# A change to a kernel

A Trainium2 kernel in raw Bass for eight cores. Each change is traced through the code before it is run; then its result is given, and at the end why.

## The inputs

From the reference program:

~~~python
kernel_name = 'mk_seq_preln_d1_jaxref_1024_152cb6'
def setup_inputs(seed: int = 0):
    np.random.seed(seed)
    _w = jnp.asarray
    def _L0_attn_setup():
        import jax, jax.numpy as jnp
        import numpy as np
        HEADS = 16
        DIM_HEAD = 64
        EPS = 1e-08
        key = jax.random.key(seed)
        ks = jax.random.split(key, 5)
        B, N, D = (2, 2048, 1024)
        inner = HEADS * DIM_HEAD
        return {'x': jax.random.normal(ks[0], (B, N, D), jnp.float32), 'Wq': jax.random.normal(ks[1], (D, inner), jnp.float32) * D ** (-0.5), 'Wkv': jax.random.normal(ks[2], (D, 2 * inner), jnp.float32) * D ** (-0.5), 'Wo': jax.random.normal(ks[3], (inner, D), jnp.float32) * inner ** (-0.5), 'bo': jax.random.normal(ks[4], (D,), jnp.float32) * 0.02}
    _L0_attn_in = _L0_attn_setup()
    def _L0_ffn_setup():
        import jax, jax.numpy as jnp
        import numpy as np
        B, S, D, H, E = (4, 2048, 1024, 2048, 8)
        key = jax.random.key(seed)
        ks = jax.random.split(key, 8)
        scale = 0.02
        return {'x': jax.random.normal(ks[0], (B, S, D), dtype=jnp.float32), 'Wr': jax.random.normal(ks[1], (D, E), dtype=jnp.float32) * scale, 'br': jnp.zeros((E,), dtype=jnp.float32), 'W1': jax.random.normal(ks[2], (E, D, H), dtype=jnp.float32) * scale, 'b1': jnp.zeros((E, H), dtype=jnp.float32), 'W2': jax.random.normal(ks[3], (E, H, D), dtype=jnp.float32) * scale, 'b2': jnp.zeros((E, D), dtype=jnp.float32)}
    _L0_ffn_in = _L0_ffn_setup()
    _d = {
        "L0_attn_x": _L0_attn_in["x"],
        "L0_attn_Wq": _L0_attn_in["Wq"],
        "L0_attn_Wkv": _L0_attn_in["Wkv"],
        "L0_attn_Wo": _L0_attn_in["Wo"],
        "L0_attn_bo": _L0_attn_in["bo"],
        "L0_ffn_Wr": _L0_ffn_in["Wr"],
        "L0_ffn_br": _L0_ffn_in["br"],
        "L0_ffn_W1": _L0_ffn_in["W1"],
        "L0_ffn_b1": _L0_ffn_in["b1"],
        "L0_ffn_W2": _L0_ffn_in["W2"],
        "L0_ffn_b2": _L0_ffn_in["b2"],
    }
    _x0 = _d["L0_attn_x"]
    _d["L0_attn_x"] = jax.random.normal(jax.random.fold_in(jax.random.key(seed), 1), (8, 4096, 1024), dtype=_x0.dtype)
    del _x0
    return _d
~~~

## The kernel

This version passes the check below. Parts that the changes do not touch are left out, as marked.

~~~python
import numpy as np
import ml_dtypes
import concourse.bass as bass
import concourse.mybir as mybir
from concourse.bass_utils import run_bass_kernel_spmd
from concourse.bass_core_rust import IndirectOffsetOnAxis
from contextlib import ExitStack
F32 = mybir.dt.float32
BF16 = mybir.dt.bfloat16
I32 = mybir.dt.int32
AF = mybir.ActivationFunctionType
ALU = mybir.AluOpType
AX = mybir.AxisListType
N, DM, NHEAD, DH, NE, HFF = 4096, 1024, 16, 64, 8, 2048
NT, NG = 32, 8
EPS_LN = 1e-5
# ... lines 17 to 25 stand in the diff
W1C, W2C = 4 * HFF + 16, 8 * DM + DM
PIECES = 4
XC = DM + DM // 2
SKIP = 16384.0
class Steps:
    def __init__(self, eng, sem):
        self.eng, self.sem, self.n = eng, sem, 0
    def done(self, inst):
        inst.then_inc(self.sem, 1)
        self.n += 1
    def wait(self):
        self.eng.wait_ge(self.sem, self.n)
class Room:
    def __init__(self, nc, base):
        self.nc, self.base, self.here = nc, base, 0
    def at(self, offset):
        self.here = offset
    def put(self, name, shape, dtype):
        size = 4 if dtype in (F32, I32) else 2
        for n in shape[1:]:
            size *= n
        t = self.nc.alloc_sbuf_tensor_at(name, shape, dtype, offset=self.base + self.here)
        self.here += (size + 31) // 32 * 32
        assert self.here <= 2 * ROOM, name
        return t
def table_columns():
    at, out = 0, {}
    for name, n in (("first", NE), ("place", NE), ("k128", NT), ("iota_b", 128), ("iota_a", NTL), ("start", NTL),
                    ("inner", NTL), ("part", 1), ("piece", NRUN * PIECES), ("tile1", NT)):
        out[name] = (at, at + n)
        at += n
    return out, at
TAB, TABC = table_columns()
ROOM = 101888
def build_program(debug=False):
# ... lines 61 to 66 left out
    x_in = din("x_in", [N, DM])
    wq = din("wq", [DM, DM])
    wkv = din("wkv", [DM, 2 * DM])
    wo = din("wo", [DM, DM])
    bo_b = din("bo_b", [128, DM])
    wr = din("wr", [DM, NE])
    br_b = din("br_b", [128, NE])
    w1 = din("w1", [NE, DM, HFF])
    b1_l = din("b1_l", [NE, 128, 16])
    w2 = din("w2", [NE, HFF, DM])
    b2_b = din("b2_b", [NE, 128, DM])
    tri_in = din("tri", [128, 2, 128], BF16)
    before_in = din("before", [128, 128], BF16)
    all1_in = din("all1", [128, 128], BF16)
    tab_in = din("tab", [128, TABC])
    ident_in = din("ident", [128, 128], BF16)
    y_out = nc.dram_tensor("y_out", [N, DM], F32, kind="ExternalOutput").ap()
    kv_hbm = dscr("kv_hbm", [8, 128, NG, KVC], BF16)
# ... lines 85 to 88 left out
    sem = lambda name: ctx.enter_context(nc.semaphore(name))
    sb = lambda *a: ctx.enter_context(nc.sbuf_tensor(*a))
    ident = sb("ident_s", [128, 128], BF16)
    tri = sb("tri_s", [128, 2, 128], BF16)
    before = sb("before_s", [128, 128], BF16)
    all1 = sb("all1_s", [128, 128], BF16)
    tab_sb = sb("tab_sb", [128, TABC], F32)
    tab = lambda name: tab_sb[:, TAB[name][0]:TAB[name][1]]
    bo_sb = sb("bo_sb", [128, DM], F32)
    br_sb = sb("br_sb", [128, NE], F32)
# ... lines 99 to 107 left out
    where = Room(nc, nc.sbuf_base - 2 * ROOM)
    where.at(0)
    wo_bf = where.put("wo_bf", [128, 8, DM], BF16)
    attn_tm = where.put("attn_tm", [128, RING, 4, 128], BF16)
    attn_fm = where.put("attn_fm", [128, 2, 8, 128], BF16)
    x2_sb = where.put("x2_sb", [128, 4, DM], F32)
    xn2_tm = where.put("xn2_tm", [128, 4, DM], BF16)
# ... lines 115 to 117 left out
    bn1_sb = where.put("bn1_sb", [128, 2, 12], F32)
    mv1_sb = where.put("mv1_sb", [128, 2, 2], F32)
    var1_sb = where.put("var1_sb", [128, 2], F32)
    rstd1_sb = where.put("rstd1_sb", [128, 2], F32)
    mr1_sb = where.put("mr1_sb", [128, 2], F32)
    bn2_sb = where.put("bn2_sb", [128, 4, 12], F32)
    mv2_sb = where.put("mv2_sb", [128, 4, 2], F32)
    var2_sb = where.put("var2_sb", [128, 4], F32)
    rstd2_sb = where.put("rstd2_sb", [128, 4], F32)
    mr2_sb = where.put("mr2_sb", [128, 4], F32)
    tail_end = where.here
    wkv_bf = where.put("wkv_bf", [128, 8, 2 * DM], BF16)
# ... lines 130 to 140 stand in the diff
    w1_odd = where.put("w1_odd", [128, W1C], F32)
    w2_odd = where.put("w2_odd", [128, W2C], F32)
    where.at(max(where.here, tail_end))
    w1_even = where.put("w1_even", [128, W1C], F32)
    w2_even = where.put("w2_even", [128, W2C], F32)
    xT_sb = where.put("xT_sb", [128, 2, 8, 128], BF16)
    h_buf = where.put("h_buf", [128, 2, 16, 128], BF16)
    routing_at = where.here
# ... lines 149 to 183 left out
    routing_end = where.here
    for i in range(3):
        rows[i] = where.put("row%d" % i, [128, XC], F32)
    where.at(routing_at)
    for i in range(3, NROW):
        rows[i] = where.put("row%d" % i, [128, XC], F32)
    y_tmp = where.put("y_tmp", [128, 2, DM], F32)
    assert where.here <= routing_end
    w1_run, w2_run = (w1_even, w1_odd), (w2_even, w2_odd)
    PS01 = ctx.enter_context(nc.psum_tensor("PS01", [128, 2, 2, 512], F32))
    PO = ctx.enter_context(nc.psum_tensor("PO", [128, 2, 4, 128], F32))
    PA = ctx.enter_context(nc.psum_tensor("PA", [128, 512], F32))
    PB = ctx.enter_context(nc.psum_tensor("PB", [128, 512], F32))
    BANK = (PA[:], PB[:])
    TURN = (PA[:].bitcast(BF16), PB[:].bitcast(BF16))
# ... lines 199 to 212 stand in the diff
    s_var1, s_rstd1, s_xn, s_ones = sem("s_var1"), sem("s_rstd1"), sem("s_xn"), sem("s_ones")
    s_f, s_fc = sem("s_f"), sem("s_fc")
    s_s, s_exp, s_msk, s_o, s_nrm = (sem("s_" + n) for n in ("s", "exp", "msk", "o", "nrm"))
    s_xbo = sem("s_xbo")
    s_var2, s_rstd2, s_xn2 = sem("s_var2"), sem("s_rstd2"), sem("s_xn2")
    s_sub, s_pe, s_hot, s_rk = (sem("s_" + n) for n in ("sub", "pe", "hot", "rk"))
    s_wix, s_idp, s_id, s_ids, s_gp, s_g, s_gs = (sem("s_" + n) for n in ("wix", "idp", "id", "ids", "gp", "g", "gs"))
    s_xp, s_xc, s_h1, s_h, s_y, s_ya, s_yb = (sem("s_" + n) for n in ("xp", "xc", "h1", "h", "y", "ya", "yb"))
    NS = NG * 8
# ... lines 222 to 239 stand in the diff
        for i in range(4):
            out += [("turn", t + i + 1, 0)] if i < 3 else []
            out += [("out", t + i, 0), ("out", t + i, 1)]
        route = [("turn2", t, 0)]
        for i in range(4):
            route += [("turn2", t + i + 1, 0)] if i < 3 else []
            route += [("route", t + i, 0)]
        return out, route
    fills, fill_no = [], {}
    def number(item):
        fill_no[item] = len(fills)
        fills.append(item)
# ... lines 252 to 271 stand in the diff
                here, room_left = first[item], per_unit + edge.get(first[item], 0)
            k = number(item)
            for i in range(8):
                while room_left <= 0 and here < n1 - 1:
                    here += 1
                    room_left += per_unit + edge.get(here, 0)
                n = here
                put(pe_at, n, k, i)
# ... lines 280 to 293 stand in the diff
                put(act_at, n + 2, "rstd2", a // 4)
                put(sp_at, n + 2, "x2", a // 4)
# ... lines 296 to 313 stand in the diff
            n += 1 if r == 0 else PIECES
            n += RUN - 1 if r < t // RUN else t % RUN
        return 16 * n
# ... lines 317 to 334 stand in the diff
        store_xn2(e, NG - 1)
        for i in range(NROW):
            e.wait_ge(s_out[i], 16 * (NTL // NROW))
    def transfer(e, what, a):
        if what == "x":
            load_x(e, a)
        elif what == "xb":
            load_xb(e, a)
        elif what == "x2":
            store_x2(e, a)
# ... lines 345 to 385 stand in the diff
                    ).then_inc(s_x2st, 16)
    def store_xn2(e, qc):
        e.wait_ge(s_xn2, 4 * (qc + 1))
        e.dma_start(row_hbm[qc * 512:(qc + 1) * 512, DM:XC].bitcast(BF16).rearrange("(t p) d -> p t d", p=128),
                    xn2_tm[:]).then_inc(s_xn2st, 16)
    def wait_stage_b(e):
        e.wait_ge(s_fc, len(fills))
        e.wait_ge(s_x2st, 16 * NG)
# ... lines 394 to 406 stand in the diff
            n = CONVERT_FROM + i * (CONVERT_TO - CONVERT_FROM) // (NE * 24)
            if n >= unit0[8 * qc + 8] - 8:
                add_bias(e, qc)
                qc += 1
            e.wait_ge(s_s, 2 * n)
            convert(e, i // 24, i % 24)
        for qc in range(qc, NG):
            add_bias(e, qc)
        for table, at, bias in ((w1_hbm, 4 * HFF, b1_l), (w2_hbm, 8 * DM, b2_b)):
            e.dma_start(table.rearrange("(e p) c -> p e c", p=128)[:, :, at:], bias.rearrange("e p c -> p e c")
# ... lines 417 to 419 left out
        e.wait_ge(s_x2st, 16 * NG)
        e.wait_ge(s_xn2st, 16 * NG)
# ... lines 422 to 430 left out
        for t in range(NTL):
# ... lines 432 to 444 left out
                wh, wb, ws = (w1_hbm, w1_run, s_w1) if j < 2 else (w2_hbm, w2_run, s_w2)
                for k in (j % 2 * 2, j % 2 * 2 + 1):
                    fetch_piece(e, wh, wb, r, k, ws)
            if t % RUN < RUN - 1:
                e.wait_ge(s_ya, 2 * (t + 1))
                fetch_changed(e, w2_hbm, w2_run, t + 1, s_w2, last_row)
            e.wait_ge(s_yb, 2 * (t + 1))
# ... lines 452 to 457 stand in the diff
            to, rows_in = w1_hbm[sl, i * HFF // 2:(i + 1) * HFF // 2], w1[ex, i * 128:(i + 1) * 128, :]
        else:
            i -= 8
            to, rows_in = w2_hbm[sl, i * DM // 2:(i + 1) * DM // 2], w2[ex, i * 128:(i + 1) * 128, :]
# ... lines 462 to 468 stand in the diff
        e.indirect_dma_start(rows[t % NROW][:], None, row_hbm, IndirectOffsetOnAxis(gidx[:, t:t + 1], 0)
                             ).then_inc(s_row[t % NROW], 16)
    def fetch_changed(e, src, dst, t, landing, last_row):
        par = t // RUN % 2
        e.indirect_dma_start(dst[par][:], None, src, IndirectOffsetOnAxis(widx[:, t:t + 1], 0),
                             bounds_check=last_row, oob_is_err=False).then_inc(landing[par], 16)
    def fetch_piece(e, src, dst, r, k, landing):
        c = src.shape[1] // PIECES
        e.indirect_dma_start(dst[r % 2][:, k * c:(k + 1) * c], None, src.rearrange("r (k c) -> (r k) c", k=PIECES),
                             IndirectOffsetOnAxis(pidx[:, r, k:k + 1], 0)).then_inc(landing[r % 2], 16)
    def tensor_prog(e):
        def fill(k, i):
            what, a, j = fills[k]
            if i == 0:
                if what == "xturn":
                    e.wait_ge(s_xn, a + 1)
                elif what == "v":
                    e.wait_ge(s_fc, fill_no["xturn", a, 0] + 1)
                elif what in ("k", "q"):
                    e.wait_ge(s_fc, fill_no["xturn", 4 * a + 3, 0] + 1)
                elif what == "turn":
                    e.wait_ge(s_nrm, 8 * (a // 4) + 8)
                elif what == "out":
                    e.wait_ge(s_fc, fill_no["turn", a, 0] + 1)
                elif what == "turn2":
# ... lines 494 to 511 stand in the diff
                m = e.matmul(bank, attn_fm[:, a % 2, i, :], wo_bf[:, i, j * 512:(j + 1) * 512],
                             start=i == 0, stop=i == 7)
            elif what == "turn2":
                m = e.transpose(turned, xn2_tm[:, a % 4, at], ident[:])
            elif what == "route":
# ... lines 517 to 558 stand in the diff
            if n < NU:
# ... lines 560 to 566 stand in the diff
            if n >= LAG:
                weighted(n - LAG)
        for part in TAIL:
            for k in part:
                for i in range(8):
                    fill(k, i)
        e.wait_ge(s_hot, 1)
        hot = hot_bf[:].rearrange("p e t -> p (e t)")
        e.matmul(RK[:, 0:NE * NT], before[:], hot, start=True, stop=True)
        e.matmul(RK[:, NE * NT:2 * NE * NT], all1[:], hot, start=True, stop=True).then_inc(s_rk, 1)
# ... lines 577 to 586 left out
        def turn_rows(t):
# ... lines 588 to 590 left out
            xn = rows[t % NROW][:, DM:XC].bitcast(BF16)
            for dc in range(8):
                i = e.transpose(TURN[0][:, dc * 128:(dc + 1) * 128],
                                xn[:, dc * 128:(dc + 1) * 128], ident[:])
            i.then_inc(s_xp, 1)
        turn_rows(0)
        for t in range(NTL):
            par = t // RUN % 2
            w1_t = w1_run[par][:, 0:4 * HFF].bitcast(BF16).rearrange("p (c h) -> p c h", h=HFF)
            w2_t = w2_run[par][:, 0:8 * DM].bitcast(BF16).rearrange("p (c d) -> p c d", d=DM)
            e.wait_ge(s_xc, t + 1)
            e.wait_ge(s_w1[par], landed(t))
            for hc in range(16):
                if t and hc % 4 == 0:
                    e.wait_ge(s_h, 16 * (t - 1) + hc + 4)
                for dc in range(8):
                    i = e.matmul(H1[hc // 4][:, hc % 4 * 128:(hc % 4 + 1) * 128], w1_t[:, dc, hc * 128:(hc + 1) * 128],
                                 xT_sb[:, t % 2, dc, :], start=dc == 0, stop=dc == 7)
# ... lines 609 to 612 left out
            e.wait_ge(s_w2[par], landed(t))
            if t == 0:
                e.wait_ge(s_gs, 1)
            for half in range(2):
                if t:
                    e.wait_ge(s_ya, 2 * (t - 1) + half + 1)
                for hc in range(16):
                    if half == 0 and hc % 4 == 0:
                        e.wait_ge(s_h, 16 * t + hc + 4)
                    i = e.matmul(PV[half], h_buf[:, t % 2, hc, :], w2_t[:, hc, half * 512:(half + 1) * 512],
                                 start=hc == 0, stop=hc == 15)
# ... lines 624 to 635 stand in the diff
            own.wait()
            e.tensor_scalar_add(var1_sb[:], mv1_sb[:, :, 1], EPS_LN).then_inc(s_var1, 1)
        def norm1(p):
# ... lines 639 to 677 stand in the diff
                e.tensor_copy(xn2_fm[:, a % 2], turned).then_inc(s_fc, 1)
            elif what == "out":
                sl = slice(j * 512, (j + 1) * 512)
                e.wait_ge(s_xbo, a + 1)
                e.tensor_add(x2_sb[:, a % 4, sl], bank, x2_sb[:, a % 4, sl]).then_inc(s_fc, 1)
                e.wait_ge(s_fc, k + 1)
                own.done(e.bn_stats(bn2_sb[:, a % 4, j * 6:j * 6 + 6], x2_sb[:, a % 4, sl]))
                if j:
# ... lines 686 to 691 stand in the diff
            e.tensor_scalar_add(var2_sb[:], mv2_sb[:, :, 1], EPS_LN).then_inc(s_var2, 1)
        def norm2(t):
            qc, qt = t // 4, t % 4
            if qt == 0:
                e.wait_ge(s_rstd2, qc + 1)
                own.done(e.scalar_tensor_tensor(mr2_sb[:], mv2_sb[:, :, 0], -1.0, rstd2_sb[:], ALU.mult, ALU.mult))
                own.wait()
                if qc:
                    e.wait_ge(s_xn2st, 16 * qc)
            e.tensor_scalar(xn2_tm[:, qt, :], x2_sb[:, qt, :], rstd2_sb[:, qt:qt + 1], mr2_sb[:, qt:qt + 1],
                            ALU.mult, ALU.add).then_inc(s_xn2, 1)
        def masks(n):
            u, kb, d = units[n]
            e.wait_ge(s_exp, n + 1)
            p = pT_sb[:, n % NPT, :, d * 128:(d + 1) * 128]
            e.tensor_mul(p, p, tri[:]).then_inc(s_msk, 1)
        def normalize(u):
            e.wait_ge(s_o, unit0[u + 1])
            den = o_den[:].rearrange("p (h q) -> p h q", h=2)
            own.done(e.tensor_scalar_add(den, PO[:, :, :, 64], EPS_ATT))
            own.wait()
            own.done(e.reciprocal(o_rec[:], o_den[:]))
            own.wait()
            if u >= RING:
                e.wait_ge(s_f, fill_no["turn", 4 * ((u - RING) // 8) + 3, 0] + 1)
# ... lines 717 to 734 stand in the diff
            if n < NU and on_diagonal(n):
                masks(n)
            for what, a in dve_at.get(n, ()):
                if what == "take":
                    take(a)
                elif what == "stat1":
                    stat1(a)
                elif what == "norm1":
                    norm1(a)
                elif what == "var2":
                    var2()
                elif what == "norm2":
# ... lines 747 to 760 left out
        own.done(e.scalar_tensor_tensor(cand_sb[:], sub_sb[:], 0.0,
                                        tab("first").unsqueeze(1).to_broadcast([128, NT, NE]),
# ... lines 763 to 823 left out
        e.tensor_scalar(planes[:, :, 1, :], onehot_a[:], tab("part"), None, ALU.mult).then_inc(s_idp, 1)
# ... lines 825 to 833 left out
        own.done(e.tensor_scalar(trow_sb[:], texp_sb[:, 1:NTL + 1], 128.0, tab("part"), ALU.mult, ALU.add))
# ... lines 835 to 875 left out
        for t in range(NTL):
            if t + 1 < NTL:
                copy_rows(t + 1)
            par = t // RUN % 2
            e.wait_ge(s_w2[par], landed(t))
            b2 = w2_run[par][:, 8 * DM:W2C]
            x2 = rows[t % NROW][:, 0:DM]
            for half in range(2):
                sl = slice(half * 512, (half + 1) * 512)
                e.wait_ge(s_y, 2 * t + half + 1)
                e.tensor_add(y_tmp[:, t % 2, sl], PV[half], b2[:, sl]).then_inc(s_ya, 1)
                e.wait_ge(s_ya, 2 * t + half + 1)
                e.scalar_tensor_tensor(x2[:, sl], y_tmp[:, t % 2, sl], gate_sb[:, t:t + 1], x2[:, sl],
                                       ALU.mult, ALU.add).then_inc(s_yb, 1)
    def scalar_prog(e):
        own = Steps(e, s_act)
        def rstd1(p):
            e.wait_ge(s_var1, p + 1)
            own.done(e.activation(rstd1_sb[:], var1_sb[:], AF.Ln))
            own.wait()
            e.activation(rstd1_sb[:], rstd1_sb[:], AF.Exp, scale=-0.5).then_inc(s_rstd1, 1)
        def rstd2(qc):
            e.wait_ge(s_var2, qc + 1)
# ... lines 899 to 905 stand in the diff
            e.wait_ge(s_s, 2 * (n + 1))
            if n >= NPT:
                e.wait_ge(s_o, n - NPT + 1)
            e.activation(pT_sb[:, n % NPT, :, d * 128:512], PS01[:, n % 2, :, d * 128:512], AF.Exp
                         ).then_inc(s_exp, 1)
            for what, a in act_at.get(n, ()):
                if what == "rstd1":
                    rstd1(a)
                elif what == "rstd2":
                    rstd2(a)
        e.wait_ge(s_o, NU)
# ... lines 917 to 919 left out
        rstd2(NG - 1)
        e.wait_ge(s_sub, 1)
        e.activation(pe_sb[:], sub_sb[:], AF.Exp).then_inc(s_pe, 1)
        for t in range(NTL):
            par = t // RUN % 2
            b1 = w1_run[par][:, 4 * HFF:W1C]
            e.wait_ge(s_w1[par], landed(t))
# ... lines 927 to 941 left out
def _get_nc(debug=False):
    key = bool(debug)
    if key not in _NC_CACHE:
        _NC_CACHE[key] = build_program(debug=debug)
    return _NC_CACHE[key]
def _prep_inputs(inputs):
    g = {k: np.asarray(v) for k, v in inputs.items()}
    x = np.ascontiguousarray(g["L0_attn_x"], dtype=np.float32)
    wq = np.ascontiguousarray(g["L0_attn_Wq"], dtype=np.float32)
    wkv = np.ascontiguousarray(g["L0_attn_Wkv"], dtype=np.float32)
    wo = np.ascontiguousarray(g["L0_attn_Wo"], dtype=np.float32)
    bo = np.ascontiguousarray(g["L0_attn_bo"], dtype=np.float32)
    wr = np.ascontiguousarray(g["L0_ffn_Wr"], dtype=np.float32)
# ... lines 955 to 959 left out
    bo_b = np.ascontiguousarray(np.broadcast_to(bo[None, :], (128, DM)))
    br_b = np.ascontiguousarray(np.broadcast_to(br[None, :], (128, NE)))
    b1_l = np.ascontiguousarray(b1.reshape(NE, 16, 128).transpose(0, 2, 1))
    b2_b = np.ascontiguousarray(np.broadcast_to(b2[:, None, :], (NE, 128, DM)))
    p = np.arange(128)
    bf = ml_dtypes.bfloat16
    tri = np.repeat((p[None, None, :] >= p[:, None, None]), 2, axis=1).astype(bf)
    before = (p[:, None] < p[None, :]).astype(bf)
    all1 = np.ones((128, 128), dtype=bf)
    tile = np.arange(NTL, dtype=np.float32)
    col = dict(first=NE - np.arange(NE), place=np.arange(NE) * RUN * 128, k128=np.arange(NT) * 128,
               iota_b=np.arange(128), iota_a=tile, start=tile * 128, inner=(tile % RUN != 0) | (tile == 0),
               part=p[:, None], piece=np.tile(np.arange(PIECES), NRUN), tile1=np.arange(NT) + 1)
# ... lines 973 to 975 left out
    ident = np.eye(128, dtype=bf)
    shared = dict(wq=wq, wkv=wkv, wo=wo, bo_b=bo_b, wr=wr, br_b=br_b,
                  w1=w1, b1_l=b1_l, w2=w2, b2_b=b2_b,
                  tri=np.ascontiguousarray(tri), before=before, all1=all1, tab=tab, ident=ident)
    in_maps = []
    for b in range(8):
        m = dict(shared)
        m["x_in"] = np.ascontiguousarray(x[b])
        in_maps.append(m)
    return in_maps
def kernel(**inputs):
    in_maps = _prep_inputs(inputs)
# ... lines 988 to 991 left out
~~~

## The check

Each version is built for the chip and then run in the instruction-level simulator with its race detector on. The run must end, and the outputs must be finite and agree with the reference within bounds. A version can fail by a data race, a semaphore race, a deadlock, NaN or inf, wrong values, a read of memory that it has not written, or a refusal by the build. The simulator fills memory that was never written with NaN and refuses most reads of bytes that still belong to an earlier tile.

## Change 1, to the kernel above

~~~diff
--- before.py
+++ after.py
@@ -17,9 +17,9 @@
 EPS_ATT = 1e-8
 VP = 66
 NPT = 6
-RING = 10
+RING = 14
 KVC = 512 + 8 * VP
-NKS = 3
+NKO, NQ = 3, 3
 RUN, NTL = 5, 40
 NRUN = NTL // RUN
 NROW = 5
@@ -130,11 +130,11 @@
     wq_bf = where.put("wq_bf", [128, 8, DM], BF16)
     x_g = where.put("x_g", [128, 2, DM], F32)
     xn_tm = where.put("xn_tm", [128, 2, DM], BF16)
-    xn_fm = where.put("xn_fm", [128, 4, 8, 128], BF16)
-    kv_buf = where.put("kv_buf", [128, 2, NG, KVC], BF16)
-    q_buf = where.put("q_buf", [128, 2, 8, 512], BF16)
-    k_stage = where.put("k_stage", [128, NKS, 512], BF16)
-    v_stage = where.put("v_stage", [128, 8, 4, 2 * VP], BF16)
+    xn_fm = where.put("xn_fm", [128, 2, 4, 8, 128], BF16)
+    kv_buf = where.put("kv_buf", [128, 2, NG - 1, KVC], BF16)
+    q_buf = where.put("q_buf", [128, NQ, 512], BF16)
+    k_own = where.put("k_own", [128, NKO, 512], BF16)
+    v_own = where.put("v_own", [128, 8, 4, 2 * VP], BF16)
     pT_sb = where.put("pT_sb", [128, NPT, 2, 512], BF16)
     attention_end = where.here
     where.at(0)
@@ -199,14 +199,15 @@
     PV = (PO[:, 0].rearrange("p a b -> p (a b)"), PO[:, 1].rearrange("p a b -> p (a b)"))
     RK = PB
     H1 = (PS01[:, 0, 0, :], PS01[:, 0, 1, :], PS01[:, 1, 0, :], PS01[:, 1, 1, :])
-    s_cst, s_wr, s_wkv, s_wq, s_wo = (sem("s_" + n) for n in ("cst", "wr", "wkv", "wq", "wo"))
-    s_xg, s_xb = sem("s_xg"), sem("s_xb")
+    s_idt, s_cst, s_wr, s_wo = (sem("s_" + n) for n in ("idt", "cst", "wr", "wo"))
+    s_wq, s_wk, s_wv = ([sem("s_%s%d" % (n, i)) for i in range(2)] for n in ("wq", "wk", "wv"))
+    s_xg, s_xb, s_x0 = sem("s_xg"), sem("s_xb"), [sem("s_x0a"), sem("s_x0b")]
     s_kv = [sem("s_kv0"), sem("s_kv1")]
     s_w1, s_w2 = [sem("s_w1a"), sem("s_w1b")], [sem("s_w2a"), sem("s_w2b")]
     s_w1pre, s_w2pre = sem("s_w1pre"), sem("s_w2pre")
     s_row = [sem("s_row%d" % i) for i in range(NROW)]
-    s_kv0st, s_vst = sem("s_kv0st"), sem("s_vst")
-    s_kst = [sem("s_kst%d" % i) for i in range(NKS)]
+    s_vst = [sem("s_vst0"), sem("s_vst1")]
+    s_kst = [sem("s_kst%d" % i) for i in range(NKO)]
     s_x2st, s_xn2st, s_cv = sem("s_x2st"), sem("s_xn2st"), sem("s_cv")
     s_out = [sem("s_out%d" % i) for i in range(NROW)]
     s_dve, s_act = sem("s_dve"), sem("s_act")
@@ -222,18 +223,28 @@
     unit0, units = [], []
     for u in range(NS):
         unit0.append(len(units))
-        units += [(u, 4 * (u // 8) + d, d) for d in range(4)] + [(u, kb, 0) for kb in range(4 * (u // 8))]
+        units += [(u, kb, 0) for kb in range(4 * (u // 8))] + [(u, 4 * (u // 8) + d, d) for d in range(4)]
     unit0.append(len(units))
     NU = len(units)
     LAG = 3
     def on_diagonal(n):
-        return n - unit0[units[n][0]] < 4
-    def before_attention(c):
-        t = 4 * c
-        values = [("v", t + i // 2, i % 2) for i in range(8)]
-        head = [("xturn", t, 0), ("xturn", t + 1, 0)] + values[:2]
-        rest = [("xturn", t + 2, 0), ("xturn", t + 3, 0)] + values[2:]
-        return head, rest, [("k", c, f) for f in range(8)] + [("q", c, f) for f in range(8)]
+        return n >= unit0[units[n][0] + 1] - 4
+    def during(c):
+        todo = []
+        for f in range(8):
+            nq, nf = (c, f + 1) if f < 7 else (c + 1, 0)
+            if nq < NG:
+                todo += [(f - 0.2, ("q", nq, nf)), (f + 0.1, ("k", nq, nf))]
+        for i in range(4):
+            todo.append((i + 0.4 if c else 0.7 * i + 0.6, ("v", 4 * c + i, 1)))
+            if c < NG - 1:
+                todo.append(((0.6 if c else 2.6) + 0.8 * i, ("xturn", 4 * c + 4 + i, 0)))
+                todo.append(((4.1 + i if c else 5.3 + 0.5 * i), ("v", 4 * c + 4 + i, 0)))
+            if c:
+                t = 4 * c - 4 + i
+                todo += [(0.3 + 1.1 * i, ("turn", t, 0)), (0.7 + 1.1 * i, ("out", t, 0)), (0.8 + 1.1 * i, ("out", t, 1)),
+                         (5.3 + 0.6 * i, ("turn2", t, 0)), (5.7 + 0.6 * i, ("route", t, 0))]
+        return [item for at, item in sorted(todo, key=lambda x: x[0])]
     def after_attention(c):
         t = 4 * c
         out = [("turn", t, 0)]
@@ -252,20 +263,30 @@
         return fill_no[item]
     def weight(item):
         return 27 if item[0] in ("v", "k", "q", "out") else 8
-    START = [number(item) for part in before_attention(0) for item in part]
+    START = [number(item) for item in [("xturn", t, 0) for t in range(4)] + [("v", t, 0) for t in range(4)]
+             + [("q", 0, 0), ("k", 0, 0)]]
     pe_at, dve_at, act_at, sp_at = {}, {}, {}, {}
     def put(where_at, n, what, arg):
         where_at.setdefault(n, []).append((what, arg))
+    def layer_norm(n, p):
+        put(dve_at, n, "stat1", p)
+        put(act_at, n + 2, "rstd1", p)
+        put(dve_at, n + 3, "norm1", p)
+        if p < NT // 2 - 1:
+            put(sp_at, n + 4, "x", p + 1)
+    put(sp_at, 2, "x", 2)
+    put(sp_at, 6, "constants", 0)
+    layer_norm(5, 2)
     for qc in range(NG):
         n0, n1 = unit0[8 * qc], unit0[8 * qc + 8]
-        head, rest, last = before_attention(qc + 1) if qc < NG - 1 else ([], [], [])
-        out, route = after_attention(qc - 1) if qc else ([], [])
-        todo = head + out + rest + route + last
-        share = 1 if qc < NG - 1 else 0.6
+        todo = during(qc)
+        share = 1 if qc < NG - 1 else 0.9
         edge = {unit0[8 * qc + f] + LAG: 13.5 for f in range(8)}
         total = sum(weight(item) for item in todo)
         per_unit = (total - 13.5 * 8 * share) / (share * (n1 - n0 - (8 if qc else 0)))
         first = {("turn", 4 * qc - 4, 0): n0 + LAG + 2}
+        if qc == 0:
+            first["xturn", 4, 0] = 9
         here, room_left = n0, per_unit
         for item in todo:
             if here < first.get(item, n0):
@@ -280,14 +301,9 @@
                 room_left -= weight(item) / 8
             put(dve_at, n, "take", k)
             what, a, j = item
-            if what == "xturn" and a % 4 == 1 or what == "k" and j == 3 and qc < NG - 2:
-                p = a // 2 + 1 if what == "xturn" else 2 * a + 2
-                put(dve_at, n, "stat1", p)
-                put(act_at, n + 2, "rstd1", p)
-                put(dve_at, n + 3, "norm1", p)
-                if p < NT // 2 - 1:
-                    put(sp_at, n + 4, "x", p + 1)
-                if what == "xturn":
+            if what == "xturn" and a % 2 and a < NT - 1:
+                layer_norm(n, a // 2 + 1)
+                if a % 4 == 1:
                     first["xturn", a + 1, 0] = n + 4
             if what == "out" and a % 4 == 3 and j == 1:
                 put(dve_at, n, "var2", a // 4)
@@ -296,18 +312,26 @@
                 for i in range(4):
                     put(dve_at, n + 3 + i, "norm2", a - 3 + i)
                     first["turn2", a - 3 + i, 0] = n + 4 + i
-                put(sp_at, n + 8, "xn2", a // 4)
-                put(sp_at, n + 8, "xb", a // 4 + 1)
+                put(sp_at, n + 10, "xn2", a // 4)
+                put(sp_at, max(n + 11, unit0[8 * qc + 6]), "xb", a // 4 + 1)
+            if what == "k" and a < NG - 1:
+                put(sp_at, n + 2, "k", (a, j))
+            if what == "v" and a % 4 == 3 and a // 4 < NG - 1:
+                put(sp_at, n + 2, "v", (a // 4, j))
+            if what == "q":
+                assert n < unit0[8 * a + j], (item, n)
             if what == "k":
-                put(sp_at, n + 1, "k", (a, j))
-            if what == "v" and a % 4 == 3 and j == 1:
-                put(sp_at, n + 1, "v", a // 4)
+                assert n < unit0[8 * a + j + 1] - 4, (item, n)
+            if what == "v":
+                assert n < unit0[8 * (a // 4) + 4 * j + 1] - 4 + LAG, (item, n)
     for u in range(8, NS):
-        put(sp_at, unit0[u - 1] + LAG + 1, "kv", u)
+        put(sp_at, unit0[u - 1] - 4 + LAG + 1, "kv", u)
     TAIL = [[number(item) for item in part] for part in after_attention(NG - 1)]
-    side = lambda u: 0 if u < 8 else (u + 1) % 2
+    side = lambda u: u % 2
     def kv_loads(u):
-        return sum(side(w) == side(u) for w in range(8, u + 1))
+        return (u - 8) // 2 + 1
+    def key_stores(slot, m):
+        return sum(w % NKO == slot for w in range(min(m, 8 * (NG - 1))))
     def landed(t):
         n = 0
         for r in range(t // RUN % 2, t // RUN + 1, 2):
@@ -317,18 +341,13 @@
     NCV = 24 * NE + 2
     CONVERT_FROM, CONVERT_TO = unit0[8], unit0[60]
     def sync_prog(e):
-        load_x(e, 0)
-        for dst, src in ((ident, ident_in), (tri, tri_in), (before, before_in), (all1, all1_in),
-                         (tab_sb, tab_in), (bo_sb, bo_b), (br_sb, br_b)):
-            e.dma_start(dst[:], src).then_inc(s_cst, 16)
-        load_x(e, 1)
-        load_xb(e, 0)
-        load_x(e, 2)
-        e.wait_ge(s_fc, START[-1] + 1)
-        e.wait_ge(s_ones, 1)
-        e.dma_start(kv_hbm[:, :, 0, :].rearrange("f p c -> p f c"), kv_buf[:, 0]).then_inc(s_kv0st, 16)
-        load_x(e, 3)
-        for n in range(NU + LAG + 9):
+        load_first(e, 0)
+        e.dma_start(ident[:], ident_in).then_inc(s_idt, 16)
+        e.dma_start(tri[:], tri_in).then_inc(s_idt, 16)
+        load_first(e, 1)
+        store_k(e, 0, 0)
+        store_v(e, 0, 0)
+        for n in range(NU + LAG + 11):
             for what, a in sp_at.get(n, ()):
                 transfer(e, what, a)
         store_x2(e, NG - 1)
@@ -345,41 +364,46 @@
         elif what == "xn2":
             store_xn2(e, a)
         elif what == "k":
-            c, f = a
-            m = 8 * (c - 1) + f
-            e.wait_ge(s_fc, fill_no["k", c, f] + 1)
-            e.dma_start(kv_hbm[f, :, c, 0:512], k_stage[:, m % NKS, :]).then_inc(s_kst[m % NKS], 16)
+            store_k(e, *a)
         elif what == "v":
-            e.wait_ge(s_fc, fill_no["v", 4 * a + 3, 1] + 1)
-            e.dma_start(kv_hbm[:, :, a, 512:KVC].rearrange("f p c -> p f c"),
-                        v_stage[:].rearrange("p f t c -> p f (t c)")).then_inc(s_vst, 16)
+            store_v(e, *a)
         elif what == "kv":
             load_kv(e, a)
+        elif what == "constants":
+            for dst, src in ((br_sb, br_b), (bo_sb, bo_b), (tab_sb, tab_in), (before, before_in), (all1, all1_in)):
+                e.dma_start(dst[:], src).then_inc(s_cst, 16)
+    def store_k(e, c, f):
+        m = 8 * c + f
+        e.wait_ge(s_fc, fill_no["k", c, f] + 1)
+        e.dma_start(kv_hbm[f, :, c, 0:512], k_own[:, m % NKO, :]).then_inc(s_kst[m % NKO], 16)
+    def store_v(e, c, half):
+        fs = slice(4 * half, 4 * half + 4)
+        e.wait_ge(s_ones, 1)
+        e.wait_ge(s_fc, fill_no["v", 4 * c + 3, half] + 1)
+        e.dma_start(kv_hbm[fs, :, c, 512:KVC].rearrange("f p c -> p f c"),
+                    v_own[:, fs].rearrange("p f t c -> p f (t c)")).then_inc(s_vst[half], 16)
+    def load_first(e, pair):
+        e.dma_start(x2_sb[:, 2 * pair:2 * pair + 2, :],
+                    x_in[pair * 256:(pair + 1) * 256, :].rearrange("(t p) d -> p t d", p=128)).then_inc(s_x0[pair], 16)
     def load_x(e, pair):
-        if pair:
+        if pair > 2:
             e.wait_ge(s_xn, 2 * pair)
         e.dma_start(x_g[:], x_in[pair * 256:(pair + 1) * 256, :].rearrange("(t p) d -> p t d", p=128)
                     ).then_inc(s_xg, 16)
     def load_xb(e, qc):
-        if qc:
-            e.wait_ge(s_x2st, 16 * qc)
-            e.wait_ge(s_xn2, 4 * qc)
+        e.wait_ge(s_x2st, 16 * qc)
+        e.wait_ge(s_xn2, 4 * qc)
         e.dma_start(x2_sb[:], x_in[qc * 512:(qc + 1) * 512, :].rearrange("(t p) d -> p t d", p=128)
                     ).then_inc(s_xb, 16)
     def load_kv(e, u):
         qc, fc, par = u // 8, u % 8, side(u)
-        if u == 9:
-            e.wait_ge(s_s, 2 * unit0[8])
-            e.wait_ge(s_o, unit0[8])
-        elif u > 9:
-            e.wait_ge(s_s, 2 * unit0[u - 1])
-            e.wait_ge(s_o, unit0[u - 1])
-        if fc == 0:
-            e.wait_ge(s_kv0st, 16)
-            for i in range(NKS):
-                e.wait_ge(s_kst[i], 16 * ((8 * qc - i + NKS - 1) // NKS))
-            e.wait_ge(s_vst, 16 * qc)
-        e.dma_start(kv_buf[:, par, 0:qc + 1, :], kv_hbm[fc, :, 0:qc + 1, :]).then_inc(s_kv[par], 16)
+        if u >= 10:
+            e.wait_ge(s_s, 2 * (unit0[u - 1] - 4))
+            e.wait_ge(s_o, unit0[u - 1] - 4)
+        slot = (u - 8) % NKO
+        e.wait_ge(s_kst[slot], 16 * key_stores(slot, u - 7))
+        e.wait_ge(s_vst[fc // 4], 16 * qc)
+        e.dma_start(kv_buf[:, par, 0:qc, :], kv_hbm[fc, :, 0:qc, :]).then_inc(s_kv[par], 16)
     def store_x2(e, qc):
         e.wait_ge(s_fc, fill_no["out", 4 * qc + 3, 1] + 1)
         e.dma_start(row_hbm[qc * 512:(qc + 1) * 512, 0:DM].rearrange("(t p) d -> p t d", p=128), x2_sb[:]
@@ -394,13 +418,14 @@
         e.wait_ge(s_xn2st, 16 * NG)
     def gpsimd_prog(e):
         e.dma_start(wr_bf[:], wr.rearrange("(dc p) e -> p dc e", p=128)).then_inc(s_wr, 16)
-        for dc in range(8):
-            e.dma_start(wkv_bf[:, dc, :], wkv[dc * 128:(dc + 1) * 128, :]).then_inc(s_wkv, 16)
-        for dc in range(8):
-            e.dma_start(wq_bf[:, dc, :], wq[dc * 128:(dc + 1) * 128, :]).then_inc(s_wq, 16)
-        for dc in range(8):
-            e.dma_start(wo_bf[:, dc, :], wo[dc * 128:(dc + 1) * 128, :]).then_inc(s_wo, 16)
-        e.wait_ge(s_cst, 112)
+        for half in range(2):
+            load_weights(e, wkv_bf, wkv, DM + 512 * half, s_wv[half])
+            load_weights(e, wq_bf, wq, 512 * half, s_wq[half])
+            load_weights(e, wkv_bf, wkv, 512 * half, s_wk[half])
+        for half in range(2):
+            load_weights(e, wo_bf, wo, 512 * half, s_wo)
+        e.wait_ge(s_cst, 80)
+        e.wait_ge(s_xn, 4)
         add_bias(e, 0)
         qc = 1
         for i in range(NE * 24):
@@ -452,6 +477,9 @@
             e.indirect_dma_start(y_out, IndirectOffsetOnAxis(sidx[:, t:t + 1], 0),
                                  rows[t % NROW][:, 0:DM], None,
                                  bounds_check=last_token, oob_is_err=False).then_inc(s_out[t % NROW], 16)
+    def load_weights(e, dst, src, column, landing):
+        cs = slice(column, column + 512)
+        e.dma_start(dst[:, :, cs], src[:, cs].rearrange("(dc p) c -> p dc c", p=128)).then_inc(landing, 16)
     def convert(e, ex, i):
         sl = slice(ex * 128, (ex + 1) * 128)
         if i < 8:
@@ -462,7 +490,11 @@
         e.dma_start(to.bitcast(BF16).rearrange("p (s h) -> p s h", h=512),
                     rows_in.rearrange("p (s h) -> p s h", h=512)).then_inc(s_cv, 16)
     def add_bias(e, qc):
-        e.wait_ge(s_xb, 16 * (qc + 1))
+        if qc:
+            e.wait_ge(s_xb, 16 * qc)
+        else:
+            e.wait_ge(s_x0[0], 16)
+            e.wait_ge(s_x0[1], 16)
         for qt in range(4):
             e.tensor_tensor(x2_sb[:, qt, :], x2_sb[:, qt, :], bo_sb[:], ALU.add).then_inc(s_xbo, 1)
     def fetch_rows(e, t):
@@ -494,18 +526,22 @@
                     e.wait_ge(s_xn2, a + 1)
                 elif what == "route":
                     e.wait_ge(s_fc, fill_no["turn2", a, 0] + 1)
+                if a == 0 and what in ("q", "k") and j % 4 == 0:
+                    e.wait_ge((s_wq if what == "q" else s_wk)[j // 4], 16)
+                if a == 0 and what == "v":
+                    e.wait_ge(s_wv[j], 16)
                 if k >= 2:
                     e.wait_ge(s_fc, k - 1)
             bank, turned, at = BANK[k % 2], TURN[k % 2][:, i * 128:(i + 1) * 128], slice(i * 128, (i + 1) * 128)
             if what == "xturn":
-                m = e.transpose(turned, xn_tm[:, a % 2, at], ident[:])
+                m = e.transpose(turned, xn_tm[:, a % 2, at] if a >= 4 else xn2_tm[:, a, at], ident[:])
             elif what == "v":
-                m = e.matmul(bank, xn_fm[:, a % 4, i, :], wkv_bf[:, i, DM + j * 512:DM + (j + 1) * 512],
+                m = e.matmul(bank, xn_fm[:, a // 4 % 2, a % 4, i, :], wkv_bf[:, i, DM + j * 512:DM + (j + 1) * 512],
                              start=i == 0, stop=i == 7)
             elif what == "k":
-                m = e.matmul(bank, wkv_bf[:, i, j * 128:(j + 1) * 128], xn_fm[:, :, i, :], start=i == 0, stop=i == 7)
+                m = e.matmul(bank, wkv_bf[:, i, j * 128:(j + 1) * 128], xn_fm[:, a % 2, :, i, :], start=i == 0, stop=i == 7)
             elif what == "q":
-                m = e.matmul(bank, wq_bf[:, i, j * 128:(j + 1) * 128], xn_fm[:, :, i, :], start=i == 0, stop=i == 7)
+                m = e.matmul(bank, wq_bf[:, i, j * 128:(j + 1) * 128], xn_fm[:, a % 2, :, i, :], start=i == 0, stop=i == 7)
             elif what == "turn":
                 m = e.transpose(turned, attn_tm[:, (8 * (a // 4) + i) % RING, a % 4, :], ident[:])
             elif what == "out":
@@ -517,42 +553,46 @@
                 m = e.matmul(bank[:, 0:NE], xn2_fm[:, a % 2, i, :], wr_bf[:, i, :], start=i == 0, stop=i == 7)
             if i == 7:
                 m.then_inc(s_f, 1)
-        e.wait_ge(s_cst, 112)
+        e.wait_ge(s_idt, 32)
         for k in START:
-            if k == fill_no["v", 0, 0]:
-                e.wait_ge(s_wkv, 128)
-            if k == fill_no["q", 0, 0]:
-                e.wait_ge(s_wq, 128)
             for i in range(8):
                 fill(k, i)
         def scores(n):
             u, kb, d = units[n]
-            qc, fc, par = u // 8, u % 8, side(u)
-            chunk, at = fc if u < 8 else kb // 4, kb % 4 * 128
+            qc, fc = u // 8, u % 8
+            at = kb % 4 * 128
             if n == unit0[u]:
                 e.wait_ge(s_fc, fill_no["q", qc, fc] + 1)
                 if u >= 8:
-                    e.wait_ge(s_kv[par], 16 * kv_loads(u))
+                    e.wait_ge(s_kv[side(u)], 16 * kv_loads(u))
+            if n == unit0[u + 1] - 4:
+                e.wait_ge(s_fc, fill_no["k", qc, fc] + 1)
+            keys = k_own[:, u % NKO, at:at + 128] if on_diagonal(n) else kv_buf[:, side(u), kb // 4, at:at + 128]
             if n >= 2:
                 e.wait_ge(s_exp, n - 1)
             for h2 in range(2):
                 hs = slice(h2 * 64, h2 * 64 + 64)
-                e.matmul(PS01[:, n % 2, h2, d * 128:512], kv_buf[hs, par, chunk, at:at + 128],
-                         q_buf[hs, qc % 2, fc, d * 128:512], start=True, stop=True).then_inc(s_s, 1)
+                e.matmul(PS01[:, n % 2, h2, d * 128:512], keys[hs], q_buf[hs, u % NQ, d * 128:512],
+                         start=True, stop=True).then_inc(s_s, 1)
         def weighted(n):
             u, kb, d = units[n]
-            chunk, at = u if u < 8 else kb // 4, 512 + kb % 4 * 2 * VP
+            fc = u % 8
+            if on_diagonal(n):
+                values = v_own[:, fc, d, :]
+            else:
+                values = kv_buf[:, side(u), kb // 4, 512 + kb % 4 * 2 * VP:512 + (kb % 4 + 1) * 2 * VP]
+            if n == unit0[u + 1] - 4:
+                e.wait_ge(s_fc, fill_no["v", u // 8 * 4 + 3, fc // 4] + 1)
             e.wait_ge(s_exp, n + 1)
             if on_diagonal(n):
                 e.wait_ge(s_msk, 4 * u + d + 1)
             if n == unit0[u] and u:
                 e.wait_ge(s_nrm, u)
             for h2 in range(2):
-                v = kv_buf[:, side(u), chunk, at + h2 * VP:at + h2 * VP + 65]
                 for qt in range(d, 4):
-                    i = e.matmul(PO[:, h2, qt, 0:65], pT_sb[:, n % NPT, h2, qt * 128:(qt + 1) * 128], v,
-                                 start=n == unit0[u] and qt == 0, stop=n == unit0[u + 1] - 1,
-                                 skip_group_check=True)
+                    i = e.matmul(PO[:, h2, qt, 0:65], pT_sb[:, n % NPT, h2, qt * 128:(qt + 1) * 128],
+                                 values[:, h2 * VP:h2 * VP + 65], start=n == unit0[u] and qt == 0,
+                                 stop=n == unit0[u + 1] - 1, skip_group_check=True)
             i.then_inc(s_o, 1)
         e.wait_ge(s_ones, 1)
         for n in range(NU + LAG):
@@ -560,7 +600,7 @@
                 scores(n)
             for k, i in pe_at.get(n, ()):
                 if k == fill_no["out", 0, 0] and i == 0:
-                    e.wait_ge(s_wo, 128)
+                    e.wait_ge(s_wo, 32)
                 if k == fill_no["route", 0, 0] and i == 0:
                     e.wait_ge(s_wr, 16)
                 fill(k, i)
@@ -624,12 +664,15 @@
                 i.then_inc(s_y, 1)
     def vector_prog(e):
         own = Steps(e, s_dve)
-        first_values = kv_buf[:, 0, :, 512:KVC].rearrange("p f (t c) -> p f t c", t=4)
         def stat1(p):
-            e.wait_ge(s_xg, 16 * (p + 1))
+            x = x2_sb[:, 2 * p:2 * p + 2] if p < 2 else x_g
+            if p < 2:
+                e.wait_ge(s_x0[p], 16)
+            else:
+                e.wait_ge(s_xg, 16 * (p - 1))
             for i in range(2):
                 for half in range(2):
-                    own.done(e.bn_stats(bn1_sb[:, i, half * 6:half * 6 + 6], x_g[:, i, half * 512:(half + 1) * 512]))
+                    own.done(e.bn_stats(bn1_sb[:, i, half * 6:half * 6 + 6], x[:, i, half * 512:(half + 1) * 512]))
             own.wait()
             for i in range(2):
                 own.done(e.bn_aggr(mv1_sb[:, i, :], bn1_sb[:, i, :]))
@@ -639,39 +682,38 @@
             e.wait_ge(s_rstd1, p + 1)
             own.done(e.scalar_tensor_tensor(mr1_sb[:], mv1_sb[:, :, 0], -1.0, rstd1_sb[:], ALU.mult, ALU.mult))
             own.wait()
-            if p:
+            x, xn = (x2_sb[:, 2 * p:2 * p + 2], xn2_tm[:, 2 * p:2 * p + 2]) if p < 2 else (x_g, xn_tm)
+            if p >= 3:
                 e.wait_ge(s_f, fill_no["xturn", 2 * p - 1, 0] + 1)
             for i in range(2):
-                e.tensor_scalar(xn_tm[:, i, :], x_g[:, i, :], rstd1_sb[:, i:i + 1], mr1_sb[:, i:i + 1],
+                e.tensor_scalar(xn[:, i, :], x[:, i, :], rstd1_sb[:, i:i + 1], mr1_sb[:, i:i + 1],
                                 ALU.mult, ALU.add).then_inc(s_xn, 1)
         def take(k):
             what, a, j = fills[k]
             bank, turned = BANK[k % 2], TURN[k % 2]
             e.wait_ge(s_f, k + 1)
             if what == "xturn":
-                if a >= 4:
-                    e.wait_ge(s_f, fill_no["q", a // 4 - 1, 7] + 1)
-                e.tensor_copy(xn_fm[:, a % 4], turned).then_inc(s_fc, 1)
+                if a >= 8:
+                    e.wait_ge(s_f, fill_no["k", a // 4 - 2, 7] + 1)
+                e.tensor_copy(xn_fm[:, a // 4 % 2, a % 4], turned).then_inc(s_fc, 1)
             elif what == "v":
                 c = a // 4
-                to = v_stage[:] if c else first_values
-                if c >= 2:
-                    e.wait_ge(s_vst, 16 * (c - 1))
-                e.tensor_copy(to[:, 4 * j:4 * j + 4, a % 4, :].rearrange("p f (h c) -> p f h c", h=2)[:, :, :, 0:64],
-                              bank.rearrange("p (f h c) -> p f h c", f=4, h=2)).then_inc(s_fc, 1)
+                if c:
+                    e.wait_ge(s_o, unit0[8 * c - 4 + 4 * j])
+                    e.wait_ge(s_vst[j], 16 * c)
+                to = v_own[:, 4 * j:4 * j + 4, a % 4, :].rearrange("p f (h c) -> p f h c", h=2)[:, :, :, 0:64]
+                e.tensor_copy(to, bank.rearrange("p (f h c) -> p f h c", f=4, h=2)).then_inc(s_fc, 1)
             elif what == "k":
-                if a == 0:
-                    to = kv_buf[:, 0, j, 0:512]
-                else:
-                    m = 8 * (a - 1) + j
-                    if m >= NKS:
-                        e.wait_ge(s_kst[m % NKS], 16 * (m // NKS))
-                    to = k_stage[:, m % NKS, :]
-                e.tensor_copy(to, bank).then_inc(s_fc, 1)
+                m = 8 * a + j
+                if m >= NKO:
+                    e.wait_ge(s_s, 2 * unit0[m - NKO + 1])
+                    e.wait_ge(s_kst[m % NKO], 16 * key_stores(m % NKO, m))
+                e.tensor_copy(k_own[:, m % NKO, :], bank).then_inc(s_fc, 1)
             elif what == "q":
-                if a >= 2:
-                    e.wait_ge(s_s, 2 * unit0[8 * (a - 1)])
-                e.tensor_scalar_mul(q_buf[:, a % 2, j, :], bank, DH ** -0.5).then_inc(s_fc, 1)
+                m = 8 * a + j
+                if m >= NQ:
+                    e.wait_ge(s_s, 2 * unit0[m - NQ + 1])
+                e.tensor_scalar_mul(q_buf[:, m % NQ, :], bank, DH ** -0.5).then_inc(s_fc, 1)
             elif what == "turn":
                 e.tensor_copy(attn_fm[:, a % 2], turned).then_inc(s_fc, 1)
             elif what == "turn2":
@@ -686,6 +728,8 @@
                     own.wait()
                     own.done(e.bn_aggr(mv2_sb[:, a % 4, :], bn2_sb[:, a % 4, :]))
             elif what == "route":
+                if a == 0:
+                    e.wait_ge(s_cst, 80)
                 e.tensor_tensor(lg_sb[:, a, :], bank[:, 0:NE], br_sb[:], ALU.add).then_inc(s_fc, 1)
         def var2():
             own.wait()
@@ -717,18 +761,15 @@
             rec = o_rec[:].rearrange("p (h q) -> p h q", h=2).unsqueeze(3).to_broadcast([128, 2, 4, 64])
             out = attn_tm[:, u % RING].rearrange("p q (h c) -> p h q c", h=2)
             e.tensor_tensor(out, PO[:, :, :, 0:64], rec, ALU.mult).then_inc(s_nrm, 1)
-        stat1(0)
-        norm1(0)
         for b in range(2):
-            e.memset(first_values[:, :, :, b * VP + 64:(b + 1) * VP], 1.0)
-            i = e.memset(v_stage[:, :, :, b * VP + 64:(b + 1) * VP], 1.0)
+            i = e.memset(v_own[:, :, :, b * VP + 64:(b + 1) * VP], 1.0)
         i.then_inc(s_ones, 1)
-        e.wait_ge(s_cst, 112)
+        for p in range(2):
+            stat1(p)
+            norm1(p)
+        e.wait_ge(s_idt, 32)
         for k in START:
             take(k)
-            if fills[k][0] == "xturn" and fills[k][1] in (1, 3):
-                stat1(fills[k][1] // 2 + 1)
-                norm1(fills[k][1] // 2 + 1)
         for n in range(NU + LAG):
             if n >= LAG and n - LAG + 1 == unit0[units[n - LAG][0] + 1]:
                 normalize(units[n - LAG][0])
@@ -899,7 +940,7 @@
             own.done(e.activation(rstd2_sb[:], var2_sb[:], AF.Ln))
             own.wait()
             e.activation(rstd2_sb[:], rstd2_sb[:], AF.Exp, scale=-0.5).then_inc(s_rstd2, 1)
-        for p in range(3):
+        for p in range(2):
             rstd1(p)
         for n in range(NU):
             u, kb, d = units[n]
~~~

### Trace

1. Hunks in order.
- Constants: `RING` 10→14, and `NKS` becomes `NKO, NQ = 3, 3`.
- Buffers: `xn_fm` doubles, `kv_buf` loses a chunk, `q_buf` becomes a 3-ring, and `k_own`/`v_own` replace the stages.
- Semaphores: new `s_idt`, `s_x0`, and split `s_wq/s_wk/s_wv/s_vst`.
- Units: off-diagonal blocks now come first. `during(c)` orders fills; START shrinks.
- Scheduler: `layer_norm`, new `sp_at` places, three asserts.
- Sync: `load_first` into `x2_sb`, late constants, `store_k`, `store_v`, new `load_kv` waits.
- GpSimd: half-matrix weight loads, `s_cst` 80, `s_xn` 4.
- Tensor: operands from `k_own`, `v_own`, `kv_buf`.
- Vector: `stat1`/`norm1` use `x2_sb`/`xn2_tm` for p<2; new waits in `take`. Scalar: `range(2)`.

2. Space. `attn_tm` +4096, `xn_fm` +8192, `kv_buf` 33280→29120 (-4160), `q_buf` 16384→3072 (-13312). The net is -5184 bytes per partition. The head before `wkv_bf` grows by 4096. Its printed large tensors give 59392 bytes, and lines 115 to 117 are left out. The odd weights end at 32832+36864=69696, so the even ones begin at the maximum of that and `tail_end`.

3. Do the three asserts hold in chunk 0, where a unit is only four trips? The total is 680, `per_unit` = (680-108)/32 = 17.875, with 13.5 more at n=3,7,...,31. Sorted order begins q1, k1, v(0,1), q2, k2, v(1,1), q3, v(2,1), k3. Last pieces fall at: q1 n=1, k1 n=2 (limit 4); k2 n=6 (8); k3 n=11 (12); k4 n=15 (16); k5 n=18 (20); k6 n=21 (24); q7 n=24 and k7 n=27 (28). v(3,1) ends at 13, limit 20-4+3=19. All hold, k3, k4 and k7 by one trip.

4. Chunk 1: total 992, `per_unit` = 884/56 = 15.8. q1 and k1 (54) finish by n=35; `first` moves `turn` to 37. q2 ends near 43 (limit 48), q7 near 80 (88), k7 near 82 (92), v(7,1) near 65 (71). Chunk 7: total 798, `per_unit` = 3.14; v(31,1) has about 510 ahead, reached near n0+142 against 159; q7 near n0+202 against 224. No assert is met.

5. Can `take` wait for scores that lie too far ahead? `k` waits `2 * unit0[m - NKO + 1]`. For m=3 that is 8, at trip 11; for m=8 it is 48, at trip 31. In chunk 1, m=15 asks 2*72 at trip 82. `v` of chunk 1, half 0, is taken from trip 23 and asks `s_o` 16, reached on trip 18; half 1 follows `turn` at 37 and asks 32, reached on trip 34. In later chunks half 0 stands after about two thirds of the work and asks only for unit 4's start. These waits lie behind the tensor queue.

6. Slot reuse. `k_own` slot m%3 last held m-3, read by the diagonal scores of unit m-3; `unit0[m-2]` scores cover it. `q_buf` is the same. `v_own` half j of chunk c-1 is last read by unit 8c-5+4j, and `unit0[8 * c - 4 + 4 * j]` covers it. Stores out are awaited through `s_kst` and `s_vst`.

7. Does a KV load see every stored chunk? `load_kv(u)` waits only for the slot of store u-8, while it also reads keys of stores u-16, u-24 in other slots. Store u-16 must have landed before `take` of k(u-13), by the `s_kst` wait there. That precedes `take` of k(u-8), whose `s_fc` value the sync engine awaited before storing it. The chain orders all older stores. The Trainium skill says that DMAs on one queue are not ordered by the queue, so this semaphore chain is what carries it. The values wait for `s_vst` 16*qc directly. The load itself reads chunks 0..qc-1, all stored.

8. `kv_buf` reuse: u and u-2 share a side. Off-diagonal work of u-2 ends at `unit0[u - 1] - 4`; both `s_s` and `s_o` are awaited there. u=8 and u=9 write fresh slots. `kv_loads` gives 1,1,2,2, matching one semaphore per side. A diagonal block no longer touches `kv_buf`.

9. PSUM accumulation. The first block of a unit now has d=0 always, covering qt 0..3, with `start` on qt 0 for each h2. Each h2 of `PO` is 4*128*4 = 2048 bytes, one bank. The start clears the bank's bits; the other columns are then overwritten, as the Trainium skill states for a matmul without the flag. Later blocks add. The final d=3 block carries `stop` on qt 3 only, which the skill says has no effect on hardware, and `skip_group_check=True` remains.

10. `xn_fm`: xturn of chunk c waits for k(c-2,7). In `during`, v half 1 (at most 3.4) and q7 (5.8) precede k7 (6.1), so that is the last reader. v half 0 belongs to the chunk before.

11. `x2_sb` and `xn2_tm` at the start. `load_first` lands on separate `s_x0`; `stat1` waits for each. The GpSimd bias adds in place only after `s_xn` 4, so both norms have read it. `norm2` overwrites `xn2_tm` after the vector engine has taken xturn 0..3. `load_xb(qc)` counts `s_xb` from 1 for qc=1, and `add_bias` asks 16*qc.

12. x loads: pair 2 at sync trip 2 fills a fresh `x_g`; `stat1(2)` asks 16*(2-1). `x` 3 asks `s_xn` 6. `norm1` p=2 writes a fresh `xn_tm`; p=3 waits for xturn 5. xturn 4 starts at trip 11, after `norm1(2)` at 8; xturn 5 ends at 15, `norm1(3)` at 18, xturn 6 at 19.

13. Removed `s_cst` 112 waits. `ident` and `tri` have `s_idt` 32 on both users. `bo_sb` is covered on GpSimd by 80 (five DMAs). `br_sb`, `tab` reach vector at `route` a=0. `before` and `all1` are read by tensor after `s_hot`, which vector raises later than its own `s_cst` wait. Weights: v waits `s_wv[j]`, q and k at j 0 and 4, `wo` 32.

14. Sync head-of-line: the k5 store sits behind `x` 4 at place 19, which needs `norm1(3)` at vector trip 18; k(1,0) needs that store at 31. No cycle. `RING` 14: u=22 waits for turn 7, done near unit 20.

15. Weighing. No fault was found. The riskiest access is `load_kv` reading older key chunks, closed by `e.wait_ge(s_kst[m % NKO], 16 * key_stores(m % NKO, m))`. What remains is a tight schedule and the omitted overlay waits. The forecast is a pass.

Verdict before the run: it passes the check (chance of passing: 85 in 100).

### Result

The version deadlocked.

~~~text
DeadlockException: Deadlock detected!
simulate(): machine quiescent with 5 timeline(s) still parked — deadlock:
  Core 0: DVE waits for PE, PE waits for DVE.
  Core 0: DVE is stuck at I-6150 (EventSemaphore, just before kernel.py:755): s_o (Sem151) is 87 and must be >= 88. PE I-10640 (Matmult, kernel.py:593) would add 1, but comes 9 instructions after I-10631, where PE is stuck; 1064 more instructions would add to it.
  Core 0: PE is stuck at I-10631 (EventSemaphore, just before kernel.py:553): s_fc (Sem147) is 83 and must be >= 85. DVE I-6160 (TensorCopy, kernel.py:705) would add 1, but comes 10 instructions after I-6150, where DVE is stuck; 300 more instructions would add to it.
  Core 0: ACT is stuck at I-945 (EventSemaphore, just before kernel.py:950): s_s (Sem148) is 182 and must be >= 184. PE I-10642 (Matmult, kernel.py:575) would add 1, but comes 11 instructions after I-10631, where PE is stuck; 2121 more instructions would add to it.
  Core 0: PL is stuck at I-33666 (EventSemaphore, just before kernel.py:490): s_s (Sem148) is 182 and must be >= 188. PE I-10642 (Matmult, kernel.py:575) would add 1, but comes 11 instructions after I-10631, where PE is stuck; 2121 more instructions would add to it.
  Core 0: SP is stuck at I-235 (EventSemaphore, just before kernel.py:383): s_fc (Sem147) is 83 and must be >= 84. DVE I-6160 (TensorCopy, kernel.py:705) would add 1, but comes 10 instructions after I-6150, where DVE is stuck; 300 more instructions would add to it.
~~~

## Trying a fix

DVE stands at line 755 in `normalize(14)`, asking `s_o` 88 = `unit0[15]`; PE's `weighted(87)` would add the last count. Both belong to trip 90. PE runs that trip's fills before `weighted`, and stands at line 553 in `route` of tile 3, fill 85, asking `s_fc` 85: the `take` of fill 84, its `turn2`. DVE holds takes 83 (the `v` of line 705) and 84 in trip 90, behind `normalize`. ACT, PL and SP only follow. The two `todo` tuples for `turn2` and `route` in `during` set it off: the removed order put another `turn2` between such a pair, now `route` can follow at once. A repair must free `normalize` from fills that wait for a take standing behind it. Reordering PE there covers every pair (`xturn`/`v`, `turn`/`out`) at every unit end; shifting times cures one.

~~~diff
--- before.py
+++ after.py
@@ -599,4 +599,7 @@
             if n < NU:
                 scores(n)
+            ends = n >= LAG and n - LAG + 1 == unit0[units[n - LAG][0] + 1]
+            if ends:
+                weighted(n - LAG)
             for k, i in pe_at.get(n, ()):
                 if k == fill_no["out", 0, 0] and i == 0:
@@ -605,5 +608,5 @@
                     e.wait_ge(s_wr, 16)
                 fill(k, i)
-            if n >= LAG:
+            if n >= LAG and not ends:
                 weighted(n - LAG)
         for part in TAIL:
~~~

At a unit's end PE now issues the last `weighted` before any fill, so `normalize` completes and the same trip's takes follow. That block waits only for its own exponential and mask from trip n - 3, and not for `v`, whose wait stands at the first diagonal block. Order inside `PO` and the count of `s_o` are unchanged, and no space is added. The later chunks, the rest of the store chain and the overlaid stage after attention have not run yet and may hide a second fault. Chance of passing: 80 in 100.

The patched version passed the check.

The pass confirms the cycle and that no second deadlock, race or wrong value lay behind it in the simulator; the patched version was not run on a chip. The patch cures the fault, at all 64 unit ends, giving up the fills issued ahead of a unit's last `weighted`. "The removed order put another `turn2` between such a pair" is false for tile 3: `after_attention` has `route` of tile 2 there, and still serves `TAIL`.

## Why change 1 failed

The rule comes from the code: in a trip that vector opens with `normalize`, no fill ahead of the awaited `weighted` may need a take of that same trip. The earlier kernel had the same order and no guard; its placement merely closed no such cycle. A chip would hang too: VectorE is strict FIFO by the Trainium skill's tensor engine page, and its hang page names unsatisfiable semaphore waits as a cause (not run).

The trace in hindsight. No step visited `normalize` against the fills of its own trip. Step 4 placed chunk 1 only as far as the three asserts, and stopped before its last fills. Step 5 tested the waits inside `take` and closed with "These waits lie behind the tensor queue", without asking what stands in front of a take on the vector queue. Step 14's "No cycle" covered only the sync queue. Step 15's "What remains is a tight schedule and the omitted overlay waits" was therefore false. The assumption was that the kept scheduler loop remained safe for the new order of fills.

The printed code showed the danger. `normalize(units[n - LAG][0])` precedes the takes, `weighted(n - LAG)` followed `fill(k, i)`, and `during` ends chunk 1 with turn2 at 7.1 and route at 7.5, weight 8 each against about 15.8 per trip. Running step 4 on to trip 90, where vector opens with `normalize(14)`, would have tested it. The patched version keeps that placement and moves the last `weighted` of a unit ahead of the fills.

To carry over. When a change reorders work in a static schedule across two in-order engines, place every item to the end of each chunk, and at each trip that opens with a cross-engine wait check that nothing the other engine issues ahead of the awaited increment needs a result that stands behind that wait.
